# Conditioned RMS-norm GEGLU feed-forward with quantised down projection and residual

A Trainium2 kernel in raw Bass, and a series of changes to it. Each change is traced through the code, then its result is given.

The kernel processes 64 tiles of 128 tokens, two per batch, in 16 units of four tiles, with the first and last units unrolled and the middle ones in hardware loops (GpSimd's loop takes the last unit too). TensorE multiplies high and low fp32r parts of the scaled input and of the up weights into gate and value banks; ScalarE applies Gelu, VectorE forms and quantises `h`, and a DMA transpose, or TensorE's own for the last tile, feeds the ternary down matmul. GpSimd computes the reciprocal norms and, from tile 2 on, the input's high and low parts, while the parts for tiles 0 and 1 come from VectorE and ScalarE. The sync queue loads both layouts of the input two tiles at a time, transposes the quantised rows and stores results. All cross-engine order comes from explicit semaphores, most of them running counts.

## The reference

~~~python
import numpy as np
import jax
import jax.numpy as jnp
def _softmax(x, axis=-1):
    return jax.nn.softmax(x, axis=axis)
def _gelu(x):
    return jax.nn.gelu(x, approximate=True)
def _silu(x):
    return jax.nn.silu(x)
def _sigmoid(x):
    return jax.nn.sigmoid(x)
def _layernorm(x, axis=-1, eps=1e-05):
    m = jnp.mean(x, axis=axis, keepdims=True)
    v = jnp.var(x, axis=axis, keepdims=True)
    return (x - m) / jnp.sqrt(v + eps)
def _scatter_add(tgt, idx, src, axis=0):
    return tgt.at[idx].add(src)
def _segment_sum(src, seg, n):
    return jax.ops.segment_sum(src, seg, n)
kernel_name = 'mk_cond_seq_d1_seqx_r4_389f8b'
def setup_inputs(seed: int=0):
    np.random.seed(seed)
    _w = jnp.asarray
    def _rec_inputs():
        import jax
        import jax.numpy as jnp
        _rk = jax.random.key(seed)
        x = -0.0003929 + 0.9999 * jax.random.normal(jax.random.fold_in(_rk, 1), (32, 256, 256), jnp.float32)
        _lenS = 256 - jax.random.randint(jax.random.fold_in(_rk, 7), (32,), 0, max(1, 256 // 4) + 1, jnp.int32)
        _lenS2 = 256 - jax.random.randint(jax.random.fold_in(_rk, 8), (32,), 0, max(1, 256 // 4) + 1, jnp.int32)
        cond_256 = -0.0209273 + 1.04763 * jax.random.normal(jax.random.fold_in(_rk, 11), (32, 64), jnp.float32)
        return (x, cond_256)
    x, cond_256 = _rec_inputs()
    def _L0_cond_setup():
        import jax, jax.numpy as jnp
        import numpy as np
        EPS = 1e-06
        def act_quant(x):
            scale = 127.0 / jnp.clip(jnp.max(jnp.abs(x), axis=-1, keepdims=True), 1e-05, None)
            return jnp.clip(jnp.round(x * scale), -128.0, 127.0) / scale
        def weight_quant(w):
            scale = 1.0 / jnp.clip(jnp.mean(jnp.abs(w)), 1e-05, None)
            return jnp.clip(jnp.round(w * scale), -1.0, 1.0) / scale
        key = jax.random.key(seed)
        k0, k1, k2, k3, k4 = jax.random.split(key, 5)
        B, S, D, FF, C = (4, 1024, 256, 1024, 64)
        return {'x': jax.random.normal(k0, (B, S, D), jnp.float32), 'cond': jax.random.normal(k1, (B, C), jnp.float32), 'norm_w': jax.random.normal(k2, (D, C), jnp.float32) * 0.02, 'up_w': jax.random.normal(k3, (2 * FF, D), jnp.float32) * 0.02, 'down_w': jax.random.normal(k4, (D, FF), jnp.float32) * 0.02}
    _L0_cond_all = _L0_cond_setup()
    _L0_cond_in = {k: v for k, v in _L0_cond_all.items() if k in ('norm_w', 'up_w', 'down_w')}
    del _L0_cond_all
    return {'x': x, 'cond_256': cond_256, 'L0_cond_norm_w': _L0_cond_in['norm_w'], 'L0_cond_up_w': _L0_cond_in['up_w'], 'L0_cond_down_w': _L0_cond_in['down_w']}
def reference(x, cond_256, L0_cond_norm_w, L0_cond_up_w, L0_cond_down_w):
    import jax
    import jax.numpy as jnp
    def _L0_cond_ref(x, cond, norm_w, up_w, down_w):
        import jax, jax.numpy as jnp
        import numpy as np
        EPS = 1e-06
        def act_quant(x):
            scale = 127.0 / jnp.clip(jnp.max(jnp.abs(x), axis=-1, keepdims=True), 1e-05, None)
            return jnp.clip(jnp.round(x * scale), -128.0, 127.0) / scale
        def weight_quant(w):
            scale = 1.0 / jnp.clip(jnp.mean(jnp.abs(w)), 1e-05, None)
            return jnp.clip(jnp.round(w * scale), -1.0, 1.0) / scale
        scale = cond @ norm_w.T + 1.0
        ms = jnp.mean(x * x, axis=-1, keepdims=True)
        h = x * (scale[:, None, :] * jax.lax.rsqrt(ms + EPS))
        u = h @ up_w.T
        val, gate = jnp.split(u, 2, axis=-1)
        h = val * jax.nn.gelu(gate, approximate=False)
        hq = h + jax.lax.stop_gradient(act_quant(h) - h)
        wq = down_w + jax.lax.stop_gradient(weight_quant(down_w) - down_w)
        y = hq @ wq.T
        return y + x
    x = _L0_cond_ref(x, cond_256, L0_cond_norm_w, L0_cond_up_w, L0_cond_down_w)
    return x
_drawn_inputs = setup_inputs
def setup_inputs(seed=0):
    import zlib
    import numpy as np
    out = dict(_drawn_inputs(seed))
    spreads = {}
    factors = {'cond_256': 8.0, 'L0_cond_norm_w': 8.0}
    for name, (base, spread) in spreads.items():
        noise = np.random.default_rng([zlib.crc32(name.encode()), seed]).standard_normal(out[name].shape)
        drawn = base * np.exp(spread * noise) if base else spread * noise
        out[name] = jnp.asarray(drawn.astype(out[name].dtype))
    for name, factor in factors.items():
        out[name] = (out[name] * factor).astype(out[name].dtype)
    return out
~~~

## The kernel

This version passes the check below.

~~~python
from contextlib import ExitStack
import concourse.bass as bass
from concourse import mybir
P = 128
def build(nc, x, x_t, cond_norm, up_w_t, down_w_t, out):
    fp32, fp32r, bf16, i16 = mybir.dt.float32, mybir.dt.float32r, mybir.dt.bfloat16, mybir.dt.int16
    ALU, ACT, AX = mybir.AluOpType, mybir.ActivationFunctionType, mybir.AxisListType
    B, _, _, D = x.shape
    D = x.shape[3]
    TPB = x.shape[2]
    C = cond_norm.shape[0]
    KD = D // P
    NP = up_w_t.shape[0]
    W = up_w_t.shape[4]
    FF = NP * W
    KF = FF // P
    TILES = B * TPB
    UNIT = 4
    UNITS = TILES // UNIT
    RMS_EPS = 1e-6
    CLIP = 1e-5
    ROUND = 1.5 * 2.0 ** 23
    ctx = ExitStack()
    with ctx:
        def sb(name, shape, dt):
            return ctx.enter_context(nc.sbuf_tensor(name, shape, dt))
        def ps(name, shape, dt):
            return ctx.enter_context(nc.psum_tensor(name, shape, dt))
        def sem(name):
            return ctx.enter_context(nc.semaphore(name))
        up_raw = sb("up_raw", [P, NP * 2, KD, W], fp32)
        up_hi = sb("up_hi", [P, NP * 2, KD, W], fp32r)
        up_lo = sb("up_lo", [P, NP * 2, KD, W], fp32r)
        down_raw = sb("down_raw", [P, KF, D], fp32)
        down_tmp = sb("down_tmp", [P, KF, D], fp32)
        down_t = sb("down_t", [P, KF, D], bf16)
        cond_norm_sb = sb("cond_norm_sb", [C, B + D], fp32)
        warm = sb("warm", [P, 256], bf16)
        scale_t = sb("scale_t", [P, KD, B], fp32)
        ones = sb("ones", [P, P], fp32)
        ident = sb("ident", [P, P], bf16)
        minus_half = sb("minus_half", [P, 1], fp32)
        rms_eps = sb("rms_eps", [P, 1], fp32)
        abs_sum = sb("abs_sum", [P, 1], fp32)
        mean_abs = sb("mean_abs", [P, 1], fp32)
        down_scale = sb("down_scale", [P, 1], fp32)
        x_all = sb("x_all", [P, B, TPB, D], fp32)
        xt_in = [sb(f"xt_in{i}", [P, KD, TPB, P], fp32) for i in range(2)]
        scaled = [sb(f"scaled{i}", [P, KD, P], fp32) for i in range(2)]
        a_hi = [sb(f"a_hi{i}", [P, KD, P], fp32r) for i in range(UNIT)]
        a_lo = [sb(f"a_lo{i}", [P, KD, P], fp32r) for i in range(UNIT)]
        squares = [sb(f"squares{i}", [P, D], fp32) for i in range(2)]
        mean_sq = sb("mean_sq", [P, UNIT], fp32)
        mean_sq_eps = sb("mean_sq_eps", [P, UNIT], fp32)
        rstd = sb("rstd", [P, UNIT], fp32)
        gelu = [sb(f"gelu{i}", [P, W], fp32) for i in range(NP)]
        h = [sb(f"h{i}", [P, FF], fp32) for i in range(2)]
        h_max = sb("h_max", [P, UNIT], fp32)
        last_max = sb("last_max", [P, 3], fp32)
        q_step = sb("q_step", [P, UNIT], fp32)
        q_scale = sb("q_scale", [P, UNIT], fp32)
        y_scale = sb("y_scale", [P, 2 * UNIT], fp32)
        q_rounded = [sb(f"q_rounded{i}", [P, FF], fp32) for i in range(2)]
        q = [sb(f"q{i}", [P, FF], bf16) for i in range(2)]
        q_t = [sb(f"q_t{i}", [P, KF, P], bf16) for i in range(2 * UNIT)]
        y_sb = [sb(f"y_sb{i}", [P, TPB, D], fp32) for i in range(4)]
        p_gate = [ps(f"p_gate{i}", [P, W], fp32) for i in range(NP)]
        p_val = [ps(f"p_val{i}", [P, W], fp32) for i in range(NP)]
        p_y = [ps(f"p_y{i}", [P, 512], fp32) for i in range(4)]
        scale_bank = [p_y[0], p_y[3]]
        TAIL = TILES - UNIT - 3
        p_tail = [p_y[1], p_y[2], p_y[3], p_y[0], p_gate[0], p_val[0]]
        p_last = [p_gate[1][:, :].bitcast(bf16), p_val[1][:, :].bitcast(bf16)]
        HALF = FF // 2
        LAST_AT = TILES - 2
        COLS = D // 2
        last_bank = [p_y[1], p_y[2]]
        def y_bank(u, j):
            static = isinstance(u, int) and UNIT * u + j >= TAIL
            return p_tail[UNIT * u + j - TAIL] if static else p_y[j % 2]
        up_in = [sem(f"up_in{i}") for i in range(NP * 2 * KD)]
        down_in = sem("down_in")
        cond_norm_in = sem("cond_norm_in")
        warm_ready = sem("warm_ready")
        xt_landed = [sem(f"xt_landed{i}") for i in range(2)]
        x_landed = [sem(f"x_landed{i}") for i in range(2)]
        stored = [sem(f"stored{i}") for i in range(4)]
        consts_ready = sem("consts_ready")
        ident_ready = sem("ident_ready")
        pool_step = sem("pool_step")
        dve_step = sem("dve_step")
        last_step = sem("last_step")
        last_rounded = sem("last_rounded")
        last_q = [sem(f"last_q{i}") for i in range(2)]
        last_qt = [sem(f"last_qt{i}") for i in range(2)]
        last_qt_ready = [sem(f"last_qt_ready{i}") for i in range(2)]
        scale_done = sem("scale_done")
        scale_ready = sem("scale_ready")
        up_hi_ready = sem("up_hi_ready")
        up_lo_ready = sem("up_lo_ready")
        abs_ready = sem("abs_ready")
        total_done = sem("total_done")
        ternary_step = sem("ternary_step")
        down_ready = sem("down_ready")
        y_scale_ready = sem("y_scale_ready")
        first_a_ready = sem("first_a_ready")
        a_ready = sem("a_ready")
        a_hi_ready = sem("a_hi_ready")
        second_a_hi_ready = sem("second_a_hi_ready")
        squares_done = sem("squares_done")
        rstd_ready = sem("rstd_ready")
        gate_done = sem("gate_done")
        val_done = sem("val_done")
        gelu_done = sem("gelu_done")
        h_done = sem("h_done")
        q_rounded_ready = sem("q_rounded_ready")
        q_ready = sem("q_ready")
        qt_landed = [sem(f"qt_landed{i}") for i in range(2 * UNIT)]
        y_done = sem("y_done")
        y_ready = sem("y_ready")
        def slot(u, j):
            return (j + UNIT, 1) if isinstance(u, int) and u == UNITS - 1 else (j, u + 1)
        def downs_at(j, first, last):
            if first or j % TPB:
                return 0
            return TPB if not last else int(j == 0)
        def early(t, c):
            return t + TPB * c
        def y_slot(u, i):
            return i + 2 if isinstance(u, int) and u == UNITS - 1 else i
        def units(eng, body, last=None):
            body(0, True)
            with eng.Fori(1, UNITS) as u:
                body(u, False)
        block = ctx.enter_context(nc.Block())
        @block.sync
        def _(sp):
            def load_xt(u, i):
                sp.dma_start(xt_in[i][:, :, :, :].rearrange("p k j q -> p (k j q)"),
                             x_t[bass.ds(2 * u + i, 1)].rearrange("b p k j q -> p (b k j q)")).then_inc(xt_landed[i], 16)
            def load_x(u, i):
                b = 2 * u + i
                sp.dma_start(x_all[:, bass.ds(b, 1), :, :],
                             x[bass.ds(b, 1)].rearrange("b p j d -> p b j d")).then_inc(x_landed[i], 16)
            def store(u, i):
                b = 2 * u + i
                n = y_slot(u, i)
                sp.wait_ge(y_ready, UNIT * u + TPB * i + TPB)
                sp.dma_start(out[bass.ds(b, 1)].rearrange("b p j d -> p b j d"),
                             y_sb[n][:, :, :].rearrange("p (b j) d -> p b j d", b=1)).then_inc(stored[n], 16)
            tiles = sp.alloc_register("tiles")
            def transpose(u, j):
                count = UNIT * u + j + 1
                if not isinstance(u, int):
                    sp.reg_mov(tiles, count)
                    count = tiles
                sp.wait_ge(q_ready, 1)
                sp.wait_ge(q_ready, count)
                n, _ = slot(u, j)
                sp.dma_start_transpose(q_t[n][:, :, :], q[j % 2][:, :]).then_inc(qt_landed[n], 16)
            def load_up(c, k):
                sp.dma_start(up_raw[:, c, k, :], up_w_t[c // 2, c % 2, :, k, :]).then_inc(up_in[c * KD + k], 16)
            load_up(0, 0)
            load_xt(0, 0)
            load_up(0, 1)
            load_up(1, 0)
            load_up(1, 1)
            load_x(0, 0)
            for c in (2, 3):
                for k in range(KD):
                    load_up(c, k)
            load_xt(0, 1)
            sp.dma_start(down_raw[:, :, :], down_w_t).then_inc(down_in, 16)
            load_x(0, 1)
            sp.wait_ge(first_a_ready, TPB)
            load_xt(1, 0)
            sp.wait_ge(squares_done, TPB)
            load_x(1, 0)
            def unit(u, first, last):
                for j in range(UNIT):
                    i = j // TPB
                    if j >= 1:
                        transpose(u, j - 1)
                    elif not first:
                        transpose(u - 1, UNIT - 1)
                    if j % TPB == 0 and not first and not last:
                        store(u - 1, i)
                    if j % TPB == TPB - 1 and not last and not (first and j == 1):
                        sp.wait_ge(a_ready, UNIT * u + j - 1)
                        sp.wait_ge(squares_done, UNIT * u + j)
                        load_xt(u + 1, i)
                        load_x(u + 1, i)
            unit(0, True, False)
            with sp.Fori(1, UNITS - 1) as u:
                unit(u, False, False)
            unit(UNITS - 1, False, True)
            store(UNITS - 2, 0)
            store(UNITS - 2, 1)
            store(UNITS - 1, 0)
            sp.wait_ge(y_ready, TILES - 1)
            sp.dma_start(out[B - 1, :, 0, :], y_sb[3][:, 0, :]).then_inc(stored[3], 16)
            sp.wait_ge(y_ready, TILES + 1)
            sp.dma_start(out[B - 1, :, 1, COLS:D], y_sb[3][:, 1, COLS:D]).then_inc(stored[3], 16)
            for i in range(2):
                sp.wait_ge(stored[i], 16 * UNITS)
            sp.wait_ge(stored[2], 16)
            sp.wait_ge(stored[3], 16 * 3)
        @block.gpsimd
        def _(pool):
            pool.memset(ones[:, :], 1.0).then_inc(consts_ready, 1)
            pool.memset(minus_half[:, :], -0.5).then_inc(pool_step, 1)
            pool.memset(rms_eps[:, :], RMS_EPS).then_inc(pool_step, 1)
            pool.memset(ident[:, :], 0.0).then_inc(pool_step, 1)
            pool.wait_ge(pool_step, 3)
            pool.affine_select(out=ident[:, :], in_=ident[:, :], compare_op=ALU.not_equal, fill=1.0, base=0,
                               pattern=[[-1, P]], channel_multiplier=1).then_inc(ident_ready, 1)
            pool.wait_ge(scale_ready, KD)
            BEFORE, PER_TILE = 3 + 2, 3
            def mean(t, j):
                pool.wait_ge(squares_done, t + 1)
                pool.tensor_tensor(mean_sq_eps[:, j:j + 1], mean_sq[:, j:j + 1], rms_eps[:, :],
                                   ALU.add).then_inc(pool_step, 1)
            def root(j, step):
                pool.wait_ge(pool_step, step)
                pool.tensor_tensor(rstd[:, j:j + 1], mean_sq_eps[:, j:j + 1], minus_half[:, :],
                                   ALU.pow).then_inc(rstd_ready, 1)
            def product(u, j):
                i, half = j // TPB, j % TPB
                scale = scale_t[:, :, bass.ds(2 * u + i, 1)].to_broadcast([P, KD, P])
                pool.tensor_tensor(scaled[j % 2][:, :, :], xt_in[i][:, :, half, :], scale,
                                   ALU.mult).then_inc(pool_step, 1)
                pool.tensor_tensor(a_hi[j][:, :, :], xt_in[i][:, :, half, :], scale,
                                   ALU.mult).then_inc(pool_step, 1)
            def low_part(j, step):
                pool.wait_ge(pool_step, step)
                pool.tensor_tensor(a_lo[j][:, :, :], scaled[j % 2][:, :, :], a_hi[j][:, :, :].bitcast(fp32),
                                   ALU.subtract).then_inc(a_ready, 1)
            mean(0, 0)
            root(0, 4)
            mean(1, 1)
            root(1, 5)
            for j in range(TPB, UNIT):
                if j % TPB == 0:
                    pool.wait_ge(xt_landed[j // TPB], 16)
                product(0, j)
                low_part(j, BEFORE + PER_TILE * (j - 2) + 2)
                mean(j, j)
                root(j, BEFORE + PER_TILE * (j - 2) + 3)
            with pool.Fori(1, UNITS) as u:
                for j in range(UNIT):
                    t = UNIT * u + j
                    step = BEFORE + PER_TILE * (t - 2)
                    if j % TPB == 0:
                        pool.wait_ge(xt_landed[j // TPB], 16 * (u + 1))
                    pool.wait_ge(val_done, NP * (t - 2))
                    mean(t, j)
                    product(u, j)
                    low_part(j, step + 3)
                    root(j, step + 3)
        @block.scalar
        def _(act):
            def square(u, j, first=False):
                if not (first and j < 2):
                    act.wait_ge(squares_done, UNIT * u + j - 1)
                i = j // TPB
                if j % TPB == 0:
                    act.wait_ge(x_landed[i], 16 * (u + 1))
                b = 2 * u + i
                act.activation(squares[j % 2][:, :], x_all[:, bass.ds(b, 1), j % TPB, :].rearrange("p b d -> p (b d)"), ACT.Square,
                               scale=D ** -0.5, accum_out=mean_sq[:, j:j + 1]).then_inc(squares_done, 1)
            def integers(u, j, first):
                t = UNIT * u + j
                act.wait_ge(q_rounded_ready, t + 1)
                if not (first and j < 2):
                    before = (u, j - 2) if j >= 2 else (u - 1, j - 2 + UNIT)
                    n, count = slot(*before)
                    act.wait_ge(qt_landed[n], 16 * count)
                act.activation(q[j % 2][:, :], q_rounded[j % 2][:, :], ACT.Copy, bias=-ROUND).then_inc(q_ready, 1)
            def high_part(c, k):
                act.wait_ge(up_in[c * KD + k], 16)
                act.activation(up_hi[:, c, k, :], up_raw[:, c, k, :], ACT.Copy).then_inc(up_hi_ready, 1)
            def early_gelu(t, c):
                n = early(t, c)
                act.wait_ge(rstd_ready, t + 1)
                act.wait_ge(gate_done, n + 1)
                if c:
                    act.wait_ge(h_done, n - 1)
                act.activation(gelu[t][:, :], p_gate[t][:, :], ACT.Gelu,
                               scale=rstd[:, t:t + 1]).then_inc(gelu_done, 1)
            act.dma_start(cond_norm_sb[:, :], cond_norm).then_inc(cond_norm_in, 16)
            act.preload_act_table(ACT.Gelu)
            high_part(0, 0)
            act.wait_ge(xt_landed[0], 16)
            for k in range(KD):
                act.wait_ge(scale_ready, k + 1)
                act.activation(a_hi[1][:, k, :], xt_in[0][:, k, 1, :], ACT.Copy,
                               scale=scale_t[:, k, 0:1]).then_inc(second_a_hi_ready, 1)
            high_part(0, 1)
            for k in range(KD):
                high_part(1, k)
            square(0, 0, True)
            square(0, 1, True)
            high_part(2, 0)
            early_gelu(0, 0)
            high_part(2, 1)
            high_part(3, 0)
            high_part(3, 1)
            early_gelu(1, 0)
            early_gelu(0, 1)
            act.wait_ge(down_in, 16)
            act.activation(down_tmp[:, :, :], down_raw[:, :, :], ACT.Abs, accum_out=abs_sum[:, :]).then_inc(abs_ready, 1)
            square(0, 2)
            early_gelu(1, 1)
            integers(0, 0, True)
            square(0, 3)
            def unit(u, first, last=False):
                for j in range(TPB if first else 0, UNIT):
                    t = UNIT * u + j
                    act.wait_ge(rstd_ready, t + 1)
                    for c in range(NP):
                        act.wait_ge(gate_done, NP * t + c + 1)
                        act.wait_ge(h_done, NP * (t - 1) + c + 1)
                        act.activation(gelu[c][:, :], p_gate[c][:, :], ACT.Gelu,
                                       scale=rstd[:, j:j + 1]).then_inc(gelu_done, 1)
                        if c == 0 and j >= 1:
                            integers(u, j - 1, first)
                        elif c == 0:
                            integers(u - 1, UNIT - 1, False)
                    if first and j == TPB:
                        act.wait_ge(ternary_step, 4)
                        act.activation(down_t[:, :, :], down_tmp[:, :, :], ACT.Copy, bias=-ROUND).then_inc(down_ready, 1)
                    if j + 2 < UNIT:
                        square(u, j + 2)
                    elif not last:
                        square(u + 1, j + 2 - UNIT)
            unit(0, True)
            with act.Fori(1, UNITS - 1) as u:
                unit(u, False)
            unit(UNITS - 1, False, last=True)
            act.wait_ge(last_rounded, 1)
            n, count = slot(UNITS - 1, UNIT - 3)
            act.wait_ge(qt_landed[n], 16 * count)
            act.activation(q[1][:, 0:HALF], q_rounded[1][:, 0:HALF], ACT.Copy, bias=-ROUND).then_inc(last_q[0], 1)
            act.wait_ge(last_qt[0], 1)
            act.activation(q_t[-1][:, 0:KF // 2, :], p_last[0][:, 0:HALF].rearrange("p (k t) -> p k t", t=P),
                           ACT.Copy).then_inc(last_qt_ready[0], 1)
            act.wait_ge(y_ready, TILES)
            act.dma_start(out[B - 1, :, 1, 0:COLS], y_sb[3][:, 1, 0:COLS]).then_inc(stored[3], 16)
        @block.vector
        def _(dve):
            nc.vector.memset(warm[:, :], 1.0).then_inc(warm_ready, 1)
            for i in range(2):
                dve.sem_inc(stored[i], 16)
            for k in range(KD):
                dve.wait_ge(scale_done, k + 1)
                nc.vector.tensor_scalar(scale_t[:, k, :], scale_bank[k][:, 0:B], 1.0, None,
                                        ALU.add).then_inc(scale_ready, 1)
                dve.wait_ge(xt_landed[0], 16)
                dve.wait_ge(scale_ready, k + 1)
                nc.vector.tensor_scalar(a_hi[0][:, k, :], xt_in[0][:, k, 0, :], scale_t[:, k, 0:1], None,
                                        ALU.mult).then_inc(a_hi_ready, 1)
            def x_low_part(t):
                for k in range(KD):
                    last = nc.vector.scalar_tensor_tensor(a_lo[t][:, k, :], xt_in[0][:, k, t, :], scale_t[:, k, 0:1],
                                                          a_hi[t][:, k, :].bitcast(fp32),
                                                          op0=ALU.mult, op1=ALU.subtract)
                last.then_inc(first_a_ready, 1)
            def low_part(c, k):
                dve.wait_ge(up_hi_ready, c * KD + k + 1)
                nc.vector.tensor_tensor(up_lo[:, c, k, :], up_raw[:, c, k, :], up_hi[:, c, k, :].bitcast(fp32),
                                        ALU.subtract).then_inc(up_lo_ready, 1)
            def early_h(t, c):
                n = early(t, c)
                dve.wait_ge(rstd_ready, t + 1)
                dve.wait_ge(val_done, n + 1)
                dve.wait_ge(gelu_done, n + 1)
                nc.vector.scalar_tensor_tensor(h[t][:, c * W:(c + 1) * W], p_val[t][:, :], rstd[:, t:t + 1],
                                               gelu[t][:, :], op0=ALU.mult, op1=ALU.mult).then_inc(h_done, 1)
            def ternary(stage):
                if stage == 0:
                    dve.wait_ge(total_done, 1)
                    nc.vector.tensor_scalar(mean_abs[:, :], p_y[1][:, 0:1], 1.0 / (FF * D), CLIP,
                                            ALU.mult, ALU.max).then_inc(ternary_step, 1)
                    dve.wait_ge(ternary_step, 1)
                    nc.vector.reciprocal(down_scale[:, :], mean_abs[:, :]).then_inc(ternary_step, 1)
                    dve.wait_ge(ternary_step, 2)
                    nc.vector.tensor_scalar(down_tmp[:, :, :], down_raw[:, :, :], down_scale[:, 0:1], ROUND,
                                            ALU.mult, ALU.add).then_inc(ternary_step, 1)
                if stage == 1:
                    dve.wait_ge(ternary_step, 3)
                    nc.vector.tensor_scalar(down_tmp[:, :, :], down_tmp[:, :, :], ROUND + 1.0, ROUND - 1.0,
                                            ALU.min, ALU.max).then_inc(ternary_step, 1)
            PER_TILE = 3
            def finish(u, j):
                i, half = j // TPB, j % TPB
                t = UNIT * u + j
                dve.wait_ge(y_done, t + 1)
                dve.wait_ge(y_scale_ready, t + 1)
                n, m = y_slot(u, i), slot(u, j)[0]
                if half == 0 and n == i:
                    dve.wait_ge(stored[i], 16 * (u + 1))
                nc.vector.scalar_tensor_tensor(y_sb[n][:, half, :], y_bank(u, j)[:, 0:D], y_scale[:, m:m + 1],
                                               x_all[:, bass.ds(2 * u + i, 1), half, :].rearrange("p b d -> p (b d)"),
                                               op0=ALU.mult, op1=ALU.add).then_inc(y_ready, 1)
            def last_quantised(t, s):
                j = t % UNIT
                dve.wait_ge(h_done, NP * (t + 1))
                nc.vector.tensor_reduce(last_max[:, 2:3], h[s][:, HALF:FF], axis=AX.X, op=ALU.max,
                                        apply_absolute_value=True).then_inc(last_step, 1)
                dve.wait_ge(last_step, 3)
                nc.vector.tensor_scalar(q_step[:, j:j + 1], last_max[:, 2:3], last_max[:, 1:2], 1.0 / 127.0,
                                        ALU.max, ALU.mult).then_inc(last_step, 1)
                dve.wait_ge(last_step, 4)
                nc.vector.reciprocal(q_scale[:, j:j + 1], q_step[:, j:j + 1]).then_inc(last_step, 1)
                finish(TAIL // UNIT, TAIL % UNIT)
                dve.wait_ge(q_ready, t - 1)
                dve.wait_ge(last_step, 5)
                for half, done in ((0, last_rounded), (1, last_step)):
                    cols = slice(half * HALF, (half + 1) * HALF)
                    nc.vector.tensor_scalar(q_rounded[s][:, cols], h[s][:, cols], q_scale[:, j:j + 1], ROUND,
                                            ALU.mult, ALU.add).then_inc(done, 1)
                m = slot(t // UNIT, j)[0]
                nc.vector.tensor_scalar(y_scale[:, m:m + 1], q_step[:, j:j + 1], mean_abs[:, 0:1], None,
                                        ALU.mult).then_inc(y_scale_ready, 1)
                n, count = slot(t // UNIT, j - 2)
                dve.wait_ge(qt_landed[n], 16 * count)
                dve.wait_ge(last_step, 6)
                nc.vector.tensor_scalar(q[s][:, HALF:FF], q_rounded[s][:, HALF:FF], ROUND, None,
                                        ALU.subtract).then_inc(last_q[1], 1)
            def quantised(u, j, t):
                s = j % 2
                step = PER_TILE * t
                is_early = isinstance(u, int) and u == 0 and j < TPB
                if is_early:
                    dve.wait_ge(h_done, early(j, NP - 1) + 1)
                else:
                    dve.wait_ge(h_done, NP * (t + 1))
                nc.vector.tensor_reduce(h_max[:, j:j + 1], h[s][:, :], axis=AX.X, op=ALU.max,
                                        apply_absolute_value=True).then_inc(dve_step, 1)
                dve.wait_ge(dve_step, step + 1)
                nc.vector.tensor_scalar(q_step[:, j:j + 1], h_max[:, j:j + 1], CLIP, 1.0 / 127.0,
                                        ALU.max, ALU.mult).then_inc(dve_step, 1)
                dve.wait_ge(dve_step, step + 2)
                nc.vector.reciprocal(q_scale[:, j:j + 1], q_step[:, j:j + 1]).then_inc(dve_step, 1)
                if not is_early:
                    dve.wait_ge(q_ready, t - 1)
                dve.wait_ge(dve_step, step + 3)
                nc.vector.tensor_scalar(q_rounded[s][:, :], h[s][:, :], q_scale[:, j:j + 1], ROUND,
                                        ALU.mult, ALU.add).then_inc(q_rounded_ready, 1)
            def rescale(u, j):
                m = slot(u, j)[0]
                nc.vector.tensor_scalar(y_scale[:, m:m + 1], q_step[:, j:j + 1], mean_abs[:, 0:1], None,
                                        ALU.mult).then_inc(y_scale_ready, 1)
            dve.wait_ge(a_hi_ready, KD)
            x_low_part(0)
            low_part(0, 0)
            dve.wait_ge(second_a_hi_ready, KD)
            x_low_part(1)
            low_part(0, 1)
            for k in range(KD):
                low_part(1, k)
            low_part(2, 0)
            early_h(0, 0)
            low_part(2, 1)
            low_part(3, 0)
            low_part(3, 1)
            early_h(1, 0)
            early_h(0, 1)
            quantised(0, 0, 0)
            early_h(1, 1)
            quantised(0, 1, 1)
            def unit(u, first, last=False):
                for j in range(TPB if first else 0, UNIT):
                    t, s = UNIT * u + j, j % 2
                    dve.wait_ge(rstd_ready, t + 1)
                    for c in range(NP):
                        dve.wait_ge(val_done, NP * t + c + 1)
                        dve.wait_ge(gelu_done, NP * t + c + 1)
                        nc.vector.scalar_tensor_tensor(h[s][:, c * W:(c + 1) * W], p_val[c][:, :],
                                                       rstd[:, j:j + 1], gelu[c][:, :],
                                                       op0=ALU.mult, op1=ALU.mult).then_inc(h_done, 1)
                        if first and j == TPB:
                            ternary(c)
                        if first and j == TPB and c == 0:
                            for done in range(TPB):
                                rescale(0, done)
                        if last and j == UNIT - 1 and c == 0:
                            dve.wait_ge(h_done, NP * t + 1)
                            nc.vector.tensor_reduce(last_max[:, 0:1], h[s][:, 0:HALF], axis=AX.X, op=ALU.max,
                                                    apply_absolute_value=True).then_inc(last_step, 1)
                            dve.wait_ge(last_step, 1)
                            nc.vector.tensor_scalar(last_max[:, 1:2], last_max[:, 0:1], CLIP, None,
                                                    ALU.max).then_inc(last_step, 1)
                        if downs_at(j, first, last) > c:
                            finish(u - 1, j + c)
                    if last and j == UNIT - 1:
                        last_quantised(t, s)
                        break
                    quantised(u, j, t)
                    rescale(u, j)
            unit(0, True)
            with dve.Fori(1, UNITS - 1) as u:
                unit(u, False)
            unit(UNITS - 1, False, last=True)
            for t in range(TAIL + 1, TILES - 1):
                finish(t // UNIT, t % UNIT)
                if t == TAIL + 2:
                    dve.wait_ge(last_qt[1], 1)
                    nc.vector.tensor_copy(q_t[-1][:, KF // 2:KF, :],
                                          p_last[1][:, 0:HALF].rearrange("p (k t) -> p k t", t=P)
                                          ).then_inc(last_qt_ready[1], 1)
            dve.wait_ge(y_scale_ready, TILES)
            for half in range(2):
                dve.wait_ge(y_done, TILES + half)
                cols = slice(half * COLS, (half + 1) * COLS)
                nc.vector.scalar_tensor_tensor(y_sb[3][:, 1, cols], last_bank[half][:, 0:COLS], y_scale[:, 7:8],
                                               x_all[:, B - 1, 1, cols], op0=ALU.mult,
                                               op1=ALU.add).then_inc(y_ready, 1)
        @block.tensor
        def _(pe):
            def keep_busy(times):
                for _ in range(times):
                    nc.tensor.matmul(p_y[2][:, 0:256], warm[:, 0:P], warm[:, :], start=True, stop=True)
            pe.wait_ge(warm_ready, 1)
            keep_busy(13)
            pe.wait_ge(cond_norm_in, 16)
            for k in range(KD):
                nc.tensor.matmul(scale_bank[k][:, 0:B], cond_norm_sb[:, B + k * P:B + (k + 1) * P],
                                 cond_norm_sb[:, 0:B], start=True, stop=True).then_inc(scale_done, 1)
            keep_busy(2)
            def first_blocks():
                for which, banks, done in ((0, p_gate, gate_done), (1, p_val, val_done)):
                    for k in range(KD):
                        piece = which * KD + k + 1
                        hi, lo = up_hi[:, which, k, :], up_lo[:, which, k, :]
                        pe.wait_ge(up_hi_ready, piece)
                        pe.wait_ge(a_hi_ready, k + 1)
                        nc.tensor.matmul(banks[0][:, :], a_hi[0][:, k, :], hi, start=(k == 0), stop=False)
                        pe.wait_ge(second_a_hi_ready, k + 1)
                        nc.tensor.matmul(banks[1][:, :], a_hi[1][:, k, :], hi, start=(k == 0), stop=False)
                        pe.wait_ge(first_a_ready, 1)
                        nc.tensor.matmul(banks[0][:, :], a_lo[0][:, k, :], hi, start=False, stop=False)
                        if piece > 1:
                            nc.tensor.matmul(banks[1][:, :], a_lo[1][:, k, :], hi, start=False, stop=False)
                        pe.wait_ge(up_lo_ready, piece)
                        last = [nc.tensor.matmul(banks[t][:, :], a_hi[t][:, k, :], lo, start=False, stop=(k == KD - 1))
                                for t in range(TPB)]
                        if piece == 1:
                            pe.wait_ge(first_a_ready, TPB)
                            nc.tensor.matmul(banks[1][:, :], a_lo[1][:, k, :], hi, start=False, stop=False)
                    for t in range(TPB):
                        last[t].then_inc(done, 1)
            def second_block(t):
                n = early(t, 1)
                for which, bank, done, read in ((0, p_gate[t], gate_done, gelu_done), (1, p_val[t], val_done, h_done)):
                    col = 2 + which
                    pe.wait_ge(read, n - 1)
                    for k in range(KD):
                        if t == 0:
                            pe.wait_ge(up_hi_ready, col * KD + k + 1)
                        nc.tensor.matmul(bank[:, :], a_hi[t][:, k, :], up_hi[:, col, k, :], start=(k == 0), stop=False)
                        nc.tensor.matmul(bank[:, :], a_lo[t][:, k, :], up_hi[:, col, k, :], start=False, stop=False)
                    for k in range(KD):
                        if t == 0:
                            pe.wait_ge(up_lo_ready, col * KD + k + 1)
                        last = nc.tensor.matmul(bank[:, :], a_hi[t][:, k, :], up_lo[:, col, k, :],
                                                start=False, stop=(k == KD - 1))
                    last.then_inc(done, 1)
            def up(u, j, c):
                t = UNIT * u + j
                if c == 0:
                    pe.wait_ge(a_ready, t - 1)
                for which, bank, done, read in ((0, p_gate[c], gate_done, gelu_done), (1, p_val[c], val_done, h_done)):
                    col = 2 * c + which
                    pe.wait_ge(read, NP * (t - 1) + c + 1)
                    products = [(a_lo[j], up_hi), (a_hi[j], up_lo), (a_hi[j], up_hi)]
                    for n, (a, w) in enumerate(products):
                        for k in range(KD):
                            last = nc.tensor.matmul(bank[:, :], a[:, k, :], w[:, col, k, :],
                                                    start=(n == 0 and k == 0),
                                                    stop=(n == len(products) - 1 and k == KD - 1))
                    last.then_inc(done, 1)
            def down(u, j):
                t = UNIT * u + j
                n, count = slot(u, j)
                pe.wait_ge(qt_landed[n], 16 * count)
                bank = y_bank(u, j)
                if bank in p_gate:
                    pe.wait_ge(gelu_done, NP * (TILES - 1) + p_gate.index(bank) + 1)
                elif bank in p_val:
                    pe.wait_ge(h_done, NP * (TILES - 1) + p_val.index(bank) + 1)
                elif isinstance(u, int) and t >= TAIL and bank is p_y[0]:
                    pe.wait_ge(y_ready, TAIL)
                for k in range(KF):
                    last = nc.tensor.matmul(bank[:, 0:D], q_t[n][:, k, :], down_t[:, k, :],
                                            start=(k == 0), stop=(k == KF - 1))
                last.then_inc(y_done, 1)
            def last_down():
                for half in range(2):
                    pe.wait_ge(y_ready, TAIL + 1 + half)
                    for k in range(KF):
                        if half == 0 and k % (KF // 2) == 0:
                            pe.wait_ge(last_qt_ready[k // (KF // 2)], 1)
                        last = nc.tensor.matmul(last_bank[half][:, 0:COLS], q_t[-1][:, k, :],
                                                down_t[:, k, half * COLS:(half + 1) * COLS],
                                                start=(k == 0), stop=(k == KF - 1))
                    last.then_inc(y_done, 1)
            def unit(u, first, last=False):
                for j in range(TPB if first else 0, UNIT):
                    up(u, j, 0)
                    for n in range(downs_at(j, first, last)):
                        down(u - 1, j + n)
                    if first and j == TPB:
                        pe.wait_ge(consts_ready, 1)
                        pe.wait_ge(abs_ready, 1)
                        nc.tensor.matmul(p_y[1][:, 0:1], ones[:, :], abs_sum[:, :], start=True,
                                         stop=True).then_inc(total_done, 1)
                    up(u, j, 1)
            first_blocks()
            for t in range(TPB):
                second_block(t)
            unit(0, True)
            pe.wait_ge(down_ready, 1)
            with pe.Fori(1, UNITS - 1) as u:
                unit(u, False)
            unit(UNITS - 1, False, last=True)
            for t in range(TAIL, TILES):
                if t == LAST_AT:
                    pe.wait_ge(ident_ready, 1)
                    for half in range(2):
                        pe.wait_ge(last_q[half], 1)
                        for k in range(KF // 2):
                            col = half * HALF + k * P
                            last = nc.tensor.transpose(p_last[half][:, k * P:(k + 1) * P], q[1][:, col:col + P],
                                                       ident[:, :])
                        last.then_inc(last_qt[half], 1)
                if t < TILES - 1:
                    down(t // UNIT, t % UNIT)
            last_down()
def kernel(x, cond_256, L0_cond_norm_w, L0_cond_up_w, L0_cond_down_w):
    import numpy as np
    import concourse.bacc as bacc
    from concourse.bass_utils import run_bass_kernel_spmd
    B, S, D = x.shape
    KD, TPB = D // P, S // P
    FF = L0_cond_down_w.shape[1]
    W = 512
    tokens = np.ascontiguousarray(x).reshape(B, P, TPB, D)
    laid = {
        "x": tokens,
        "x_t": np.ascontiguousarray(tokens.reshape(B, P, TPB, KD, P).transpose(0, 4, 3, 2, 1)),
        "cond_norm": np.ascontiguousarray(np.concatenate([np.asarray(cond_256).T, np.asarray(L0_cond_norm_w).T], axis=1)),
        "up_w_t": np.ascontiguousarray(
            np.asarray(L0_cond_up_w).reshape(2, FF // W, W, KD, P)[::-1].transpose(1, 0, 4, 3, 2)),
        "down_w_t": np.ascontiguousarray(np.asarray(L0_cond_down_w).reshape(D, FF // P, P).transpose(2, 1, 0)),
    }
    nc = bacc.Bacc("TRN2", target_bir_lowering=False, num_devices=1)
    args = [nc.dram_tensor(name, a.shape, mybir.dt.from_np(a.dtype), kind="ExternalInput").ap()
            for name, a in laid.items()]
    out = nc.dram_tensor("out", (B, P, TPB, D), mybir.dt.float32, kind="ExternalOutput").ap()
    build(nc, *args, out)
    r = run_bass_kernel_spmd(nc, [laid], core_ids=[0])
    return r.results[0]["out"].reshape(B, S, D)
~~~

## The check

Each version is built for the chip and then run in the instruction-level simulator with its race detector on. The run must end, and the outputs must be finite and agree with the reference within bounds. A version can fail by a data race (a PSUM bank conflict among them), a semaphore race, a deadlock, NaN or inf, wrong values, a read of memory that it has not written, or a refusal by the build. The simulator fills memory that was never written with NaN and refuses most reads of bytes that still belong to an earlier tile.

## Change 1, to the kernel above

~~~diff
--- before.py
+++ after.py
@@ -172,10 +172,6 @@
             load_xt(0, 1)
             sp.dma_start(down_raw[:, :, :], down_w_t).then_inc(down_in, 16)
             load_x(0, 1)
-            sp.wait_ge(first_a_ready, TPB)
-            load_xt(1, 0)
-            sp.wait_ge(squares_done, TPB)
-            load_x(1, 0)
             def unit(u, first, last):
                 for j in range(UNIT):
                     i = j // TPB
@@ -185,8 +181,10 @@
                         transpose(u - 1, UNIT - 1)
                     if j % TPB == 0 and not first and not last:
                         store(u - 1, i)
-                    if j % TPB == TPB - 1 and not last and not (first and j == 1):
-                        sp.wait_ge(a_ready, UNIT * u + j - 1)
+                    if j % TPB == TPB - 1 and not last:
+                        if first and j == 1:
+                            sp.wait_ge(first_a_ready, 1)
+                        sp.wait_ge(a_ready, UNIT * u + j)
                         sp.wait_ge(squares_done, UNIT * u + j)
                         load_xt(u + 1, i)
                         load_x(u + 1, i)
@@ -355,7 +353,8 @@
                 dve.wait_ge(scale_done, k + 1)
                 nc.vector.tensor_scalar(scale_t[:, k, :], scale_bank[k][:, 0:B], 1.0, None,
                                         ALU.add).then_inc(scale_ready, 1)
-                dve.wait_ge(xt_landed[0], 16)
+            dve.wait_ge(xt_landed[0], 16)
+            for k in range(KD):
                 dve.wait_ge(scale_ready, k + 1)
                 nc.vector.tensor_scalar(a_hi[0][:, k, :], xt_in[0][:, k, 0, :], scale_t[:, k, 0:1], None,
                                         ALU.mult).then_inc(a_hi_ready, 1)
~~~

The change moves the first `load_xt(1, 0)` and `load_x(1, 0)` into the sync engine's `unit`, alters their waits, raises the `a_ready` threshold by one, and splits the vector engine's opening loop in two. Two things are to be checked: whether every reader of tile 1 in `xt_in[0]` finishes before `load_xt(1, 0)` overwrites it, and whether each new `a_ready` count is reachable without a load queued behind it.

Tile 1 is `xt_in[0][:, k, 1, :]`. Its readers are ScalarE's two `a_hi[1]` activations and VectorE's `x_low_part(1)`, which follows `dve.wait_ge(second_a_hi_ready, KD)`. `load_xt(1, 0)` now stands behind `transpose(0, 0)`, whose `sp.wait_ge(q_ready, 1)` needs `q_rounded_ready` 1 from `quantised(0, 0, 0)` and so `h_done` 3. Every `early_h` waits on `val_done`, which TensorE increments only after `pe.wait_ge(first_a_ready, TPB)`, the count that both `x_low_part` calls make. Both readers have finished, although `sp.wait_ge(first_a_ready, 1)` alone covers only `x_low_part(0)`. Of the input's loads that chain uses only those of batches 0 and 1, issued before `unit`.

`a_ready` begins with tile 2, so tile t brings it to t - 1 and the new threshold asks for tile t + 1. At `j` = 1 that is tile 4u + 2, whose `load_xt(u, 1)` and `load_x(u, 1)` were issued before this unit. At `j` = 3 it is tile 4u + 4, which needs `load_xt(u + 1, 0)` and, through `squares_done`, `load_x(u + 1, 0)`; both were issued at `j` = 1. The largest threshold is 59 of 62 increments, so no wait depends on a load behind it. The split loop makes both `scale_ready` increments before the first `a_hi[0]` slice, and TensorE gives both `scale_done` increments before its first wait on `a_hi_ready`, so it cannot block.

Verdict: it passes the check.

Result: the version passed the check.

## Change 2, on top of change 1

~~~diff
--- before.py
+++ after.py
@@ -353,8 +353,7 @@
                 dve.wait_ge(scale_done, k + 1)
                 nc.vector.tensor_scalar(scale_t[:, k, :], scale_bank[k][:, 0:B], 1.0, None,
                                         ALU.add).then_inc(scale_ready, 1)
-            dve.wait_ge(xt_landed[0], 16)
-            for k in range(KD):
+                dve.wait_ge(xt_landed[0], 16)
                 dve.wait_ge(scale_ready, k + 1)
                 nc.vector.tensor_scalar(a_hi[0][:, k, :], xt_in[0][:, k, 0, :], scale_t[:, k, 0:1], None,
                                         ALU.mult).then_inc(a_hi_ready, 1)
~~~

The change merges the vector engine's two opening loops back into one, so each `k` computes its `scale_t` slice, waits on `xt_landed[0]`, and computes its `a_hi[0]` slice. Two things are to be checked: whether `scale_bank[1]` keeps its matmul result until the later `scale_t` read, and whether the wait on `xt_landed[0]` between the slices depends on nothing that needs the second `scale_ready` increment.

`scale_bank[1]` is `p_y[3]`, a 2 KiB bank of its own. After the two scale matmuls TensorE runs `keep_busy(2)`, which writes `p_y[2]`, and then `first_blocks`, which writes `p_gate` and `p_val`. `p_y[1]` takes the total of `abs_sum`, and `y_bank` gives `p_y[j % 2]` until `TAIL`, which is 57. The next write of `p_y[3]` is the down matmul of tile 59. The PSUM page of the Trainium skill confines a starting matmul's clearing to its own bank, so the result for `k` = 1 stays in place while VectorE is busy with `k` = 0.

`xt_landed[0]` reaches 16 through `load_xt(0, 0)`, the second instruction of the sync body, with no `wait_ge` ahead of it. The waits on `scale_ready` stand on ScalarE, GpSimd and VectorE, none of which gates that load. `scale_done` reaches 2 after `cond_norm_in` and `warm_ready`, which VectorE's opening memset gives, since both matmuls precede the first wait on `a_hi_ready`. VectorE therefore passes `xt_landed[0]` with `scale_ready` at 1, computes `a_hi[0]` slice 0, and then makes the second increment that ScalarE and GpSimd await.

Verdict: it passes the check.

Result: the version passed the check.

## Change 3, to the kernel above

~~~diff
--- before.py
+++ after.py
@@ -207,6 +207,7 @@
             sp.wait_ge(stored[3], 16 * 3)
         @block.gpsimd
         def _(pool):
+            pool.dma_start(cond_norm_sb[:, :], cond_norm).then_inc(cond_norm_in, 16)
             pool.memset(ones[:, :], 1.0).then_inc(consts_ready, 1)
             pool.memset(minus_half[:, :], -0.5).then_inc(pool_step, 1)
             pool.memset(rms_eps[:, :], RMS_EPS).then_inc(pool_step, 1)
@@ -355,7 +356,8 @@
                 dve.wait_ge(scale_done, k + 1)
                 nc.vector.tensor_scalar(scale_t[:, k, :], scale_bank[k][:, 0:B], 1.0, None,
                                         ALU.add).then_inc(scale_ready, 1)
-                dve.wait_ge(xt_landed[0], 16)
+            dve.wait_ge(xt_landed[0], 16)
+            for k in range(KD):
                 dve.wait_ge(scale_ready, k + 1)
                 nc.vector.tensor_scalar(a_hi[0][:, k, :], xt_in[0][:, k, 0, :], scale_t[:, k, 0:1], None,
                                         ALU.mult).then_inc(a_hi_ready, 1)
~~~

The change adds a gpsimd-queue DMA of `cond_norm` into `cond_norm_sb`, signalling `cond_norm_in`, and splits the vector engine's opening loop into a `scale_t` loop and an `a_hi[0]` loop. Two things are to be checked: whether each `a_hi[0]` slice is computed after its `scale_t` slice is written, and whether `pe.wait_ge(cond_norm_in, 16)` orders every write of `cond_norm_sb` before the scale matmuls read it.

`scale_ready` is incremented only by the `scale_t[:, k, :]` instructions, once each. The second loop runs `dve.wait_ge(scale_ready, k + 1)` before it reads `scale_t[:, k, 0:1]`, and both writes now come earlier in VectorE's order. Each `a_hi[0]` slice follows its scale.

`cond_norm_sb` now has two writers. ScalarE's body begins with `act.dma_start(cond_norm_sb[:, :], cond_norm).then_inc(cond_norm_in, 16)`, and GpSimd's begins with the same copy. Each writes all 64 partitions by 288 columns, and neither waits for the other. The DMA page of the Trainium skill says that the order an author has between DMAs is a waited completion semaphore, and no wait stands between these two. Two unordered writes of the same bytes are a data race.

The count is a second fault: the copies add 32, and `pe.wait_ge(cond_norm_in, 16)` can be met by eight engines' increments from each, with rows of the other eight still missing. The write pair is met first, because both copies are issued without a wait while the matmul's read must wait for their increments.

Verdict: it fails with a data race.

Result: the version failed with a data race.

~~~text
RaceCondition: Single-core race (core 0)
WRITE(cond_norm_sb) without proper synchronization with prior op WRITE(cond_norm_sb) that updates cond_norm_in to 16, but this WRITE only waited on cond_norm_in >= 0. Both are SDMA packets (numbered per (queue, engine) ring, over the whole run, in the order their producers registered them): prior is packets on HWDGE queue of Activation (qActDynamicHW) engines 0,1,2,3,4,5,6,7,8,9,10,11,12,13,14,15 (#0 on engine 0); current is packets on SWDGE queue 0 (qPoolDynamic) engines 0,1,2,3,4,5,6,7,8,9,10,11,12,13,14,15 (#0 on engine 0): different DMA queues, and nothing but a waited semaphore orders pac [cut]
[cut]
~~~

## Change 4, to the kernel above

~~~diff
--- before.py
+++ after.py
@@ -174,7 +174,6 @@
             load_x(0, 1)
             sp.wait_ge(first_a_ready, TPB)
             load_xt(1, 0)
-            sp.wait_ge(squares_done, TPB)
             load_x(1, 0)
             def unit(u, first, last):
                 for j in range(UNIT):
@@ -355,7 +354,8 @@
                 dve.wait_ge(scale_done, k + 1)
                 nc.vector.tensor_scalar(scale_t[:, k, :], scale_bank[k][:, 0:B], 1.0, None,
                                         ALU.add).then_inc(scale_ready, 1)
-                dve.wait_ge(xt_landed[0], 16)
+            dve.wait_ge(xt_landed[0], 16)
+            for k in range(KD):
                 dve.wait_ge(scale_ready, k + 1)
                 nc.vector.tensor_scalar(a_hi[0][:, k, :], xt_in[0][:, k, 0, :], scale_t[:, k, 0:1], None,
                                         ALU.mult).then_inc(a_hi_ready, 1)
~~~

The change removes the sync engine's `squares_done` wait before `load_x(1, 0)` and splits the vector engine's opening loop into a `scale_t` loop and an `a_hi[0]` loop. Two things are to be checked: whether `x_landed[0]` reaching 16 always means that `load_x(0, 0)` has landed in full, and whether both `scale_done` increments arrive without needing anything from the `a_hi[0]` loop.

`load_x(0, 0)` and `load_x(1, 0)` both increment `x_landed[0]` by 16. The awaiting line is `act.wait_ge(x_landed[i], 16 * (u + 1))` in `square(0, 0, True)`, with threshold 16. Ahead of `load_x(1, 0)` there now stands only `sp.wait_ge(first_a_ready, TPB)`. That count proves that ScalarE has finished its two `a_hi[1]` activations; `high_part(0, 1)`, `high_part(1, 0)` and `high_part(1, 1)` still lie between those and `square(0, 0, True)`. The sync engine can thus issue the second load before ScalarE's wait has passed.

By the DMA page of the Trainium skill, the 16 engines post their increments independently and completion is not FIFO per issuing engine. Eight engines that have finished both loads bring the semaphore to 16 while eight have finished neither. `square(0, 0, True)` then reads rows of `x_all[:, 0]` that have not landed. The second load writes `x_all[:, 2]`, so the shared counter is the fault: a semaphore race on `x_landed[0]`.

`scale_done` gets both increments after `cond_norm_in`, before TensorE first waits on `a_hi_ready`, so the split loop cannot block.

Verdict: it fails with a semaphore race.

Result: the version failed with a semaphore race.

~~~text
SemaphoreRace: SP (I-67) increments semaphore 113:x_landed0 from 16 to 32 and is not ordered after Activation (I-349)'s wait for it >= 16, which can be met by SP (I-57) (incremented it to 16) and also by this update: on hardware the wait may pass after either.
~~~

## Change 5, to the kernel above

~~~diff
--- before.py
+++ after.py
@@ -235,10 +235,13 @@
                 pool.wait_ge(pool_step, step)
                 pool.tensor_tensor(a_lo[j][:, :, :], scaled[j % 2][:, :, :], a_hi[j][:, :, :].bitcast(fp32),
                                    ALU.subtract).then_inc(a_ready, 1)
+            pool.wait_ge(xt_landed[0], 16)
+            product(0, 1)
+            low_part(1, 5)
             mean(0, 0)
-            root(0, 4)
+            root(0, 6)
             mean(1, 1)
-            root(1, 5)
+            root(1, 7)
             for j in range(TPB, UNIT):
                 if j % TPB == 0:
                     pool.wait_ge(xt_landed[j // TPB], 16)
~~~

The change makes gpsimd run `product(0, 1)` and `low_part(1, 5)` before its first `mean`, and raises the steps passed to the first two `root` calls by two. Two things are to be checked: whether accesses to `a_hi[1]` and `a_lo[1]` by all engines are ordered against these writes, and whether later `pool_step` and `a_ready` thresholds still identify the instructions they are meant to await.

`a_hi[1]` already has a writer: ScalarE's two activations, each incrementing `second_a_hi_ready`. In `first_blocks` TensorE waits `pe.wait_ge(second_a_hi_ready, k + 1)` and reads `a_hi[1][:, k, :]`. `product(0, 1)` now writes all of `a_hi[1]` from GpSimd, behind no wait on another engine or queue but `scale_ready` >= 2 and `xt_landed[0]` >= 16. Through `scale_done` that reaches TensorE's second scale matmul, the fifteenth in its program. The first read of `a_hi[1]` is the nineteenth, after `keep_busy(2)` and one matmul on `a_hi[0]`. GpSimd waits on nothing that this read signals, so its write can fall during or after the read: a data race on `a_hi[1]`. The write is equally unordered with ScalarE's writes, the first of which precedes that read in the chain through `second_a_hi_ready`.

The counters are broken further on. `pool_step` stands at 7 after `mean(1, 1)`, so tile 2's products bring it to 9, yet its `low_part` waits for 7. `a_ready` is one ahead, so `pe.wait_ge(a_ready, t - 1)` passes a tile early. These faults, and the doubled `a_lo[1]` write, come later in GpSimd's queue than the write to `a_hi[1]`.

Verdict: it fails with a data race.

Result: the version failed with a data race.

~~~text
RaceCondition: Single-core race (core 0)
WRITE(a_hi1) without proper synchronization with prior op READ(a_hi1) which is PE instruction #19, but this WRITE is only synchronized with PE instructions through #15.
Prior Instruction I-1060 :  PE Matmult wait:S[second_a_hi_ready]>=1 out=[dt.float32@p_gate1_set:[[512, 128], [1, 512]]] in=[dt.float32r@up_hi_set:[[4096, 128], [1, 512]], dt.float32r@a_hi1_set:[[256, 128], [1, 128]]] start_tensor_calc=True stop_tensor_calc=False tile_size=(128, 128) tile_position=(0, 0) 
Current Instruction I-210 :  PL TensorTensor out=[dt.float32r@a_hi1_set:[[256, 128], [1, 256]]] in=[dt.float32@xt_in0_set+128:[[512, 128], [256, 2], [1, 128]], dt.float32@scale_t_set:[[64, 128], [32, 2], [0, 128]]] op=AluOpType.mult  update:S[pool_step]++1
~~~

## Change 6, to the kernel above

~~~diff
--- before.py
+++ after.py
@@ -522,7 +522,7 @@
                 for _ in range(times):
                     nc.tensor.matmul(p_y[2][:, 0:256], warm[:, 0:P], warm[:, :], start=True, stop=True)
             pe.wait_ge(warm_ready, 1)
-            keep_busy(13)
+            keep_busy(10)
             pe.wait_ge(cond_norm_in, 16)
             for k in range(KD):
                 nc.tensor.matmul(scale_bank[k][:, 0:B], cond_norm_sb[:, B + k * P:B + (k + 1) * P],
~~~

The change lowers the tensor engine's first `keep_busy` call, before the wait on `cond_norm_in`, from 13 matmuls to 10. Two things are to be checked: whether the scale matmuls' reads of `cond_norm_sb` are ordered by `cond_norm_in` whatever time the warm-up takes, and whether no later instruction relies on the contents or number of the `keep_busy` writes to `p_y[2]`.

`cond_norm_sb` has one writer, `act.dma_start(cond_norm_sb[:, :], cond_norm).then_inc(cond_norm_in, 16)`, the first instruction of ScalarE's body. `cond_norm_in` has no other increment, so 16 means that the whole copy has landed. `pe.wait_ge(cond_norm_in, 16)` stands between the warm-up and both scale matmuls. With ten matmuls TensorE arrives sooner and stays at that line until the count is full. The read is ordered by the count, whatever the warm-up takes.

The `keep_busy` matmuls read `warm`, written once before `warm_ready`, and write `p_y[2][:, 0:256]`. They carry no `then_inc`, so no semaphore counts them. The scale results go to `p_y[0]` and `p_y[3]`, which are other banks. `p_y[2]` is next used as `p_tail[1]`, for tile 58, and then as `last_bank[1]`. Both chains begin with `start=(k == 0)`, which overwrites what the warm-up left, and VectorE reads the bank only after the matching `y_done`. No instruction reads the warm-up products, so three fewer of them change no value and no count.

Verdict: it passes the check.

Result: the version passed the check.
